# A change to a kernel

A Trainium2 kernel in raw Bass. Each change is traced through the code before it is run; then its result is given, and at the end why.

## The inputs

From the reference program:

~~~python
kernel_name = 'mk_perceiver_d4_seqx_r4_d2b91f'
~~~

The reference program's inputs, by name, type and shape:

~~~text
x: float32 [16, 64, 256]
ctx_1024: float32 [16, 256, 256]
mask_BxSxS2_ff0: float32 [16, 64, 256]
mask_BxS2_if0: int32 [16, 256]
mask_BxS2_bf0: bool [16, 256]
L0_xattn_ln_g: float32 [256]
L0_xattn_ln_b: float32 [256]
L0_xattn_cln_g: float32 [256]
L0_xattn_cln_b: float32 [256]
L0_xattn_Wq: float32 [256, 1024]
L0_xattn_Wkv: float32 [256, 128]
L0_xattn_Wout: float32 [1024, 256]
L0_xattn_W1: float32 [256, 2048]
L0_xattn_W2: float32 [1024, 256]
L0_attn_w_qkv: float32 [768, 256]
L0_attn_w_fc: float32 [256, 256]
L0_attn_b_fc: float32 [256]
L0_attn_gamma: float32 [256]
L0_attn_beta: float32 [256]
L0_ffn_gate_w: float32 [256, 8]
L0_ffn_c_fc: float32 [8, 256, 1024]
L0_ffn_fc_bias: float32 [8, 1, 1024]
L0_ffn_c_proj: float32 [8, 1024, 256]
L0_ffn_proj_bias: float32 [8, 1, 256]
L1_xattn_W: float32 [256, 256]
L1_xattn_b: float32 [256]
L1_attn_wq: float32 [256, 256]
L1_attn_wk_a: float32 [64, 256]
L1_attn_wk_b: float32 [256, 64]
L1_attn_wv_a: float32 [64, 256]
L1_attn_wv_b: float32 [256, 64]
L1_attn_wo: float32 [256, 256]
L1_ffn_ln1_w: float32 [256]
L1_ffn_ln1_b: float32 [256]
L1_ffn_w1: float32 [1024, 256]
L1_ffn_b1: float32 [1024]
L1_ffn_ln2_w: float32 [1024]
L1_ffn_ln2_b: float32 [1024]
L1_ffn_w2: float32 [256, 1024]
L1_ffn_b2: float32 [256]
L2_xattn_Wq: float32 [256, 256]
L2_xattn_bq: float32 [256]
L2_xattn_Wk: float32 [256, 256]
L2_xattn_bk: float32 [256]
L2_xattn_Wv: float32 [256, 256]
L2_xattn_bv: float32 [256]
L2_xattn_Wo: float32 [256, 256]
L2_xattn_bo: float32 [256]
L2_attn_k: float32 [2048, 256]
L2_attn_v: float32 [2048, 256]
L2_ffn_Wg: float32 [8, 256]
L2_ffn_W1: float32 [8, 256, 1024]
L2_ffn_b1: float32 [8, 1024]
L2_ffn_W2: float32 [8, 1024, 256]
L2_ffn_b2: float32 [8, 256]
L3_xattn_Wq: float32 [256, 64]
L3_xattn_bq: float32 [64]
L3_xattn_Wo: float32 [64, 256]
L3_xattn_bo: float32 [256]
L3_attn_Wi: float32 [256, 64]
L3_attn_bi: float32 [64]
L3_attn_conv_w: float32 [5, 64]
L3_attn_conv_b: float32 [64]
L3_attn_Wp: float32 [64, 64]
L3_attn_bp: float32 [64]
L3_attn_Wh: float32 [64, 3]
L3_attn_bh: float32 [3]
L3_attn_Wq: float32 [64, 64]
L3_attn_bq: float32 [64]
L3_attn_Wk: float32 [64, 64]
L3_attn_bk: float32 [64]
L3_attn_Wv: float32 [64, 64]
L3_attn_bv: float32 [64]
L3_attn_W1: float32 [256, 64]
L3_attn_b1: float32 [64]
L3_attn_W2: float32 [64, 64]
L3_attn_b2: float32 [64]
L3_attn_Wo: float32 [64, 256]
L3_attn_bo: float32 [256]
L3_ffn_Wg: float32 [8, 256]
L3_ffn_W1: float32 [8, 256, 1024]
L3_ffn_b1: float32 [8, 1024]
L3_ffn_W2: float32 [8, 1024, 256]
L3_ffn_b2: float32 [8, 256]
~~~

## The kernel

This version passes the check below. Parts that the changes do not touch are left out, as marked.

~~~python
from contextlib import ExitStack
from itertools import zip_longest
import concourse.bass as bass
from concourse import mybir
ALU = mybir.AluOpType
ACT = mybir.ActivationFunctionType
F32 = mybir.dt.float32
BF16 = mybir.dt.bfloat16
I32 = mybir.dt.int32
U32 = mybir.dt.uint32
AX = mybir.AxisListType.X
P = 128
BATCH, SEQ, KEYS, D = 16, 64, 256, 256
TOKENS = BATCH * SEQ
TILES = TOKENS // P
# ... lines 16 to 19 left out
EXPERTS, HID = 8, 1024
# ... lines 21 to 29 left out
EPS = 1e-5
# ... lines 31 to 46 left out
PARAMS_B = [
# ... lines 48 to 96 left out
def in_turn(*programs):
    for _ in zip_longest(*programs):
        pass
class Chain:
    def __init__(self, eng, sem):
        self.eng, self.sem, self.n = eng, sem, 0
    def go(self, ins):
        ins.then_inc(self.sem, 1)
        self.n += 1
    def settle(self):
        self.eng.wait_ge(self.sem, self.n)
# ... lines 108 to 142 left out
def build(nc, ctx, dram, out):
    def sb(name, shape, dt=F32):
        return ctx.enter_context(nc.sbuf_tensor(name, shape, dt))
    X = sb("X", [P, TILES, D])
    XNT_ALL = sb("XNT_all", [P, DC, TOKENS])
    CONST = sb("constants", [P, width(CONSTS)])
    PARAM = sb("params", [P, max(width(PARAMS_A), width(PARAMS_B) + width(PARAMS_E))])
# ... lines 150 to 152 left out
    REGION = sb("work", [P, 24160])
# ... lines 154 to 160 left out
    PS = ctx.enter_context(nc.psum_tensor("PS", [P, 4096], F32))
# ... lines 162 to 167 left out
    S = Signals(nc, ctx, 132)
# ... lines 169 to 190 left out
        def S(self, name):
            return S(f"lane {self.n}: {name}")
# ... lines 193 to 206 left out
    LANES = [Lane(0), Lane(1)]
# ... lines 208 to 212 left out
    def rstd_of(L, c, n, var, eps):
        v, y, w = L.var[:, 0:n], L.rstd[:, 0:n], L.tmp[:, 0:n]
        yield from c.step(nc.vector.tensor_scalar(v, var, eps, None, ALU.add))
        yield from c.step(nc.vector.tensor_scalar(y.bitcast(I32), v.bitcast(I32), 1, None, ALU.logical_shift_right))
        yield from c.step(nc.vector.tensor_scalar(y.bitcast(I32), y.bitcast(I32), -1.0, float(0x5F3759DF),
                                                  ALU.mult, ALU.add))
        if n == 1:
            scale = 1.0
            for m in range(3):
                yield from c.step(nc.vector.scalar_tensor_tensor(w, y, v, y, ALU.mult, ALU.mult))
                if m < 2:
                    yield from c.step(nc.vector.scalar_tensor_tensor(y, w, -3.0 * scale * scale, y, ALU.add, ALU.mult))
                    scale *= -2.0 * scale * scale
                else:
                    yield from c.step(nc.vector.tensor_scalar(w, w, -0.5 / scale ** 3, 1.5 / scale, ALU.mult, ALU.add))
                    yield from c.step(nc.vector.tensor_tensor(y, w, y, ALU.mult))
            return
        for _ in range(3):
            yield from c.step(nc.vector.tensor_tensor(w, y, y, ALU.mult))
            yield from c.step(nc.vector.scalar_tensor_tensor(w, w, -0.5, v, ALU.mult, ALU.mult))
            yield from c.step(nc.vector.scalar_tensor_tensor(y, w, 1.5, y, ALU.add, ALU.mult))
    def statistics(L, c, sources):
        for j, src in enumerate(sources):
            wide = src.shape[1]
            chunks = max(1, wide // 512)
            for k in range(chunks):
                c.go(nc.vector.bn_stats(L.stats[:, j, k, :], src[:, k * wide // chunks:(k + 1) * wide // chunks]))
        yield
        c.settle()
        for j in range(len(sources)):
            c.go(nc.vector.bn_aggr(L.mv[:, j, :], L.stats[:, j, 0:chunks, :].rearrange("p k s -> p (k s)")))
        yield
        c.settle()
# ... lines 246 to 249 left out
    def affine_norm(L, c, sources, g, b, twice=False):
        n = len(sources)
        yield from statistics(L, c, [src for src, _ in sources])
        yield from rstd_of(L, c, n, L.mv[:, 0:n, 1], EPS)
        if twice:
            yield from c.step(nc.vector.tensor_copy(L.one[6][:], L.rstd[:, 0:1]))
            yield from c.step(nc.vector.tensor_scalar(L.mv[:, 0, 1:2], L.mv[:, 0, 1:2], L.one[6][:], L.one[6][:],
                                                      ALU.mult, ALU.mult))
            yield from rstd_of(L, c, 1, L.mv[:, 0:1, 1], EPS)
            yield from c.step(nc.vector.tensor_tensor(L.rstd[:, 0:1], L.rstd[:, 0:1], L.one[6][:], ALU.mult))
        for j, (src, dst) in enumerate(sources):
            c.go(nc.vector.scalar_tensor_tensor(dst, src, L.mv[:, j, 0:1], g, ALU.subtract, ALU.mult))
        yield
        c.settle()
        for j, (_, dst) in enumerate(sources):
            c.go(nc.vector.scalar_tensor_tensor(dst, dst, L.rstd[:, j:j + 1], b, ALU.mult, ALU.add))
        yield
        c.settle()
# ... lines 268 to 325 left out
    def attention_vector(L, dve, c, tag, nk, mask, after=None):
# ... lines 327 to 329 left out
        def masked_maximum(u):
# ... lines 331 to 333 left out
            if mask is not None:
                sm = half(L.SM, u, n * nk).rearrange("p (h k) -> p h k", k=nk)
# ... lines 336 to 349 left out
    def attention_scalar(L, act, tag, nk, mask, after=None, ones=True):
# ... lines 351 to 409 left out
    class AllTiles:
        mean_var = sb("mean_var_all", [P, TILES, 2])
        bn = sb("bn_stats_all", [P, TILES, 6])
        var, rstd, tmp, rstd_once = (sb(f"{x}_all", [P, TILES]) for x in ("var", "rstd", "newton", "rstd_once"))
    def norm_all_vector(c, twice=False, g=None, b=None):
        c.settle()
        for t in range(TILES):
            c.go(nc.vector.bn_aggr(AllTiles.mean_var[:, t, :], AllTiles.bn[:, t, :]))
        c.settle()
        var, once = AllTiles.mean_var[:, :, 1], AllTiles.rstd_once[:]
        in_turn(rstd_of(AllTiles, c, TILES, var, EPS))
        if twice:
            c.do(nc.vector.tensor_copy(once, AllTiles.rstd[:]))
            c.do(nc.vector.tensor_tensor(var, var, once, ALU.mult))
            c.do(nc.vector.tensor_tensor(var, var, once, ALU.mult))
            in_turn(rstd_of(AllTiles, c, TILES, var, EPS))
            c.do(nc.vector.tensor_tensor(AllTiles.rstd[:], AllTiles.rstd[:], once, ALU.mult))
        if g is not None:
            for t in range(TILES):
                c.go(nc.vector.scalar_tensor_tensor(XN_ALL[:, t, :], X[:, t, :], AllTiles.mean_var[:, t, 0:1], g,
                                                    ALU.subtract, ALU.mult))
            c.settle()
            for t in range(TILES):
                nc.vector.scalar_tensor_tensor(XN_ALL[:, t, :], XN_ALL[:, t, :], AllTiles.rstd[:, t:t + 1], b,
                                               ALU.mult, ALU.add).then_inc(S("x normed"), 1)
            return
        for t in range(TILES):
            nc.vector.tensor_scalar(XN_ALL[:, t, :], X[:, t, :], AllTiles.mean_var[:, t, 0:1],
                                    AllTiles.rstd[:, t:t + 1], ALU.subtract, ALU.mult).then_inc(S("x normed"), 1)
    def norm_all_tensor(pe):
        for t in range(TILES):
# ... lines 441 to 443 left out
            for q in range(DC):
                last = nc.tensor.transpose(PS[:, t % 4 * 512 + q * P:t % 4 * 512 + (q + 1) * P],
                                           XN_ALL[:, t, q * P:(q + 1) * P], ident)
            last.then_inc(S("x turned"), 1)
    def norm_all_scalar(act):
        for t in range(TILES):
            act.wait_ge(S("x turned"), t + 1)
            nc.scalar.copy(XNT_ALL[:, :, t * P:(t + 1) * P],
                           PS[:, t % 4 * 512:t % 4 * 512 + D].rearrange("p (c t) -> p c t", t=P)).then_inc(S("xT out"), 1)
# ... lines 453 to 474 left out
    def lanes_block(load, vector, scalar, tensor):
        with nc.Block(no_gpsimd_drain=True) as block:
            @block.sync
            def _(sp):
                in_turn(*(tiles_of(L, load, sp) for L in LANES))
            @block.vector
            def _(dve):
                in_turn(*(tiles_of(L, vector, dve, Chain(dve, L.S("vector"))) for L in LANES))
            @block.scalar
            def _(act):
                in_turn(*(tiles_of(L, scalar, act) for L in LANES))
            @block.tensor
            def _(pe):
                in_turn(*(tiles_of(L, tensor, pe) for L in LANES))
        end()
    A = views(PARAM, PARAMS_A)
    with nc.Block(no_gpsimd_drain=True) as block:
        @block.sync
        def _(sp):
            sp.dma_start(X[:], dram["x"]).then_inc(S("loaded"), 16)
            sp.dma_start(CONST[:], dram["consts"]).then_inc(S("loaded"), 16)
            for n, (at, end_) in enumerate(zip(CUTS_OF_A, CUTS_OF_A[1:])):
                sp.dma_start(PARAM[:, at:end_], dram["params_a"][:, at:end_]).then_inc(A_LOADED[n], 16)
        @block.vector
        def _(dve):
# ... lines 500 to 503 left out
            for t in range(TILES):
                c.go(nc.vector.bn_stats(AllTiles.bn[:, t, :], X[:, t, :]))
# ... lines 506 to 509 left out
            c.go(nc.vector.tensor_scalar(COUNTING[:], PS[:, 3584:3584 + P], -1.0, None, ALU.add))
# ... lines 511 to 513 left out
        def _(pe):
            pe.wait_ge(S("loaded"), 32)
            nc.tensor.matmul(PS[:, 3584:3584 + P], K["ones"], K["tri"], start=True, stop=True).then_inc(S("counting"), 1)
# ... lines 517 to 521 left out
    GROUPS, GROUP = 2, TILES // 2
    def bank(n):
        return PS[:, 512 * n:512 * n + 512]
    SCORES, TURNS, MIXES, SIDE = [bank(0), bank(1)], [bank(2), bank(3)], [bank(4), bank(5)], [bank(6), bank(7)]
    class Group:
        def __init__(self, g):
            cut = slice(GROUP * g, GROUP * (g + 1))
            self.tiles = range(GROUP * g, GROUP * (g + 1))
            self.cols = cut
            self.var, self.rstd, self.tmp, self.once = (x[:, cut] for x in (AllTiles.var, AllTiles.rstd, AllTiles.tmp,
                                                                            AllTiles.rstd_once))
            self.tokens = slice(GROUP * P * g, GROUP * P * (g + 1))
    GROUPS_OF_TILES = [Group(g) for g in range(GROUPS)]
# ... lines 535 to 542 left out
    def group_rstd(c, g, twice=False):
        group = GROUPS_OF_TILES[g]
        c.settle()
        for t in group.tiles:
            c.go(nc.vector.bn_aggr(AllTiles.mean_var[:, t, :], AllTiles.bn[:, t, :]))
        c.settle()
        var = AllTiles.mean_var[:, group.cols, 1]
        in_turn(rstd_of(group, c, GROUP, var, EPS))
        if twice:
            c.do(nc.vector.tensor_copy(group.once, group.rstd))
            c.do(nc.vector.tensor_tensor(var, var, group.once, ALU.mult))
            c.do(nc.vector.tensor_tensor(var, var, group.once, ALU.mult))
            in_turn(rstd_of(group, c, GROUP, var, EPS))
            c.do(nc.vector.tensor_tensor(group.rstd, group.rstd, group.once, ALU.mult))
    work = Work(REGION)
    QTA = work(2 * TILES, 8, SEQ)
    KTA, VALUES_A = work(TILES, 2 * KEYS), work(4 * TILES, 64)
# ... lines 560 to 567 left out
    MASKS = [x.rearrange("p (b k) -> p b k", k=KEYS) for x in TANH]
    late = Work(REGION)
    XNA, QKT, V256 = late(TILES, D), late(4, TOKENS), late(TILES, D)
    SMZ, PRZ = late(TILES, SEQ), late(TILES, SEQ)
# ... lines 572 to 574 left out
    def a2_load(sp):
# ... lines 576 to 583 left out
        for t in range(TILES):
            sp.wait_ge(S("gated"), 2 * TILES)
            if t >= 2:
                sp.wait_ge(S("l0x masked"), PAIRS * (t - 1))
            sp.dma_start(MASKS[t % 2].rearrange("p b k -> p (b k)"), stacked("mask_f", t)).then_inc(S(f"mask {t % 2}"), 16)
# ... lines 589 to 600 left out
    def a2_vector(dve):
        c = Chain(dve, S("vector"))
        def norm_ctx(t):
            dve.wait_ge(S(f"ctx {t % 2}"), 16 * (t // 2 + 1))
            in_turn(affine_norm(LANES[0], c, [(CTX[t % 2][:, j, :], CTX[t % 2][:, j, :]) for j in range(4)],
                                A["l0x_cln_g"], A["l0x_cln_b"]))
            nc.vector.tensor_copy(LANES[0].one[7][:], K["ones"][:, 0:1]).then_inc(S("ctx normed"), 1)
# ... lines 608 to 614 left out
        def add_ffn(t):
            dve.wait_ge(S("ffn"), t + 1)
            nc.vector.tensor_tensor(X[:, t, :], X[:, t, :], SIDE[0][:, 0:D], ALU.add).then_inc(S("ffn x"), 1)
# ... lines 618 to 626 left out
        def maximum(u):
            t = u // PAIRS
            if u % PAIRS == 0:
                dve.wait_ge(S(f"mask {t % 2}"), 16 * (t // 2 + 1))
            if u == 0:
                dve.wait_ge(S("ffn"), TILES)
                dve.wait_ge(S("l0x v"), TILES)
            dve.wait_ge(S("l0x scores"), u + 1)
            if u >= 2:
# ... lines 636 to 642 stand in the diff
            nc.vector.tensor_scalar(MAXES_A[u % 2], MAXES_A[u % 2], -1.0, None, ALU.mult).then_inc(S("l0x max"), 1)
        def divide(t, r):
            dve.wait_ge(S("l0x mixed"), PAIRS * t + 4 * (r + 1))
            c.do(nc.vector.reciprocal(RECS_A[r], SUMS_A[t % 2][:, 8 * r:8 * r + 8]))
            if t:
                dve.wait_ge(S("l0x o turned"), 2 * (t - 1) + r + 1)
            nc.vector.tensor_tensor(OOA[r].rearrange("p (m d) -> p m d", d=64), MIXES[r].rearrange("p (m d) -> p m d", d=64),
                                    RECS_A[r].unsqueeze(2).broadcast_to([P, 8, 64]), ALU.mult).then_inc(S("l0x o"), 1)
        def add_attention(t):
            dve.wait_ge(S("l0x half y"), 2 * t + 2)
            nc.vector.tensor_tensor(X[:, t, :], X[:, t, :], SIDE[1][:, 0:D], ALU.add).then_inc(S("l0x x"), 1)
            dve.wait_ge(S("l0x x"), t + 1)
            c.go(nc.vector.bn_stats(AllTiles.bn[:, t, :], X[:, t, :]))
        def norm_for_l0a(g):
# ... lines 657 to 659 left out
            for t in GROUPS_OF_TILES[g].tiles:
                nc.vector.tensor_scalar(XNA[:, t, :], X[:, t, :], AllTiles.mean_var[:, t, 0:1], AllTiles.rstd[:, t:t + 1],
                                        ALU.subtract, ALU.mult).then_inc(S("l0a normed"), 1)
# ... lines 663 to 675 left out
        def weights_of_l0a(g):
            cols = GROUPS_OF_TILES[g].cols
            sm, pr, ps = (x[:, cols, :] for x in (SMZ, PRZ, bank(g).rearrange("p (t k) -> p t k", k=SEQ)))
            wide = lambda x: x[:, cols].unsqueeze(2).broadcast_to([P, GROUP, SEQ])
            dve.wait_ge(S("l0a scores"), g + 1)
            c.do(nc.vector.tensor_reduce(MAXES_Z[:, cols], ps, AX, ALU.max))
            nc.vector.tensor_tensor(sm, ps, wide(MAXES_Z), ALU.subtract).then_inc(S("l0a max"), 1)
# ... lines 683 to 687 left out
            for t in GROUPS_OF_TILES[g].tiles:
# ... lines 689 to 691 left out
        def add_l0a(g):
            tiles = GROUPS_OF_TILES[g].tiles
            for t in tiles:
# ... lines 695 to 697 left out
                    .then_inc(S("l0a added"), 1)
            dve.wait_ge(S("l0a added"), GROUP * (g + 1))
            for t in tiles:
                c.go(nc.vector.tensor_tensor(XNA[:, t, :], XNA[:, t, :], A["l0a_bfc"], ALU.add))
            c.settle()
# ... lines 703 to 708 stand in the diff
        add_l0a(1)
        c.settle()
    def a2_scalar(act):
        def keep_queries(g):
            for h in range(8):
# ... lines 714 to 749 left out
        def exps(u):
# ... lines 751 to 756 left out
            for r in range(2):
                cut, n = slice(r * KEYS, (r + 1) * KEYS), 8 * (p // 4) + 4 * r + p % 4
# ... lines 759 to 786 left out
        def keep_qkv(g):
# ... lines 788 to 791 left out
            for n in range(2):
                act.wait_ge(S("l0a v"), 2 * g + n + 1)
                t = GROUP * g + 2 * n
# ... lines 795 to 807 left out
    def a2_tensor(pe):
# ... lines 809 to 870 left out
                down(t - 1)
            keys(t)
            values(t)
        turn_hidden(TILES - 1)
        down(TILES - 1)
# ... lines 876 to 885 stand in the diff
        def turn(u):
            pe.wait_ge(S("l0x probs"), 2 * u + 2)
            if u >= 2:
                pe.wait_ge(S("l0x probsT"), u - 1)
            for i in range(4):
# ... lines 891 to 943 left out
        def turn_normed(g):
            for t in GROUPS_OF_TILES[g].tiles:
                pe.wait_ge(S("l0a normed"), t + 1)
            for i in range(DC):
                free.wait(i)
                for n, t in enumerate(GROUPS_OF_TILES[g].tiles):
# ... lines 950 to 952 left out
        def qkv(g):
# ... lines 954 to 960 left out
            for n in range(2):
                free.wait(n)
                for m in range(2):
                    t = GROUP * g + 2 * n + m
# ... lines 965 to 969 left out
            for n, t in enumerate(GROUPS_OF_TILES[g].tiles):
# ... lines 971 to 975 left out
            for n in range(2):
                pe.wait_ge(S("l0a vs"), 2 * g + n + 1)
                t = GROUP * g + 2 * n
# ... lines 979 to 1026 left out
    def experts(layer, turn, capacity, softmax_first, early_params=(), late_params=None, side=None, ahead=None, store_output=False):
# ... lines 1028 to 1071 left out
        def fetch_rows(sp, n):
            for u, (at, m) in enumerate(parts):
# ... lines 1074 to 1085 left out
        with nc.Block(no_gpsimd_drain=True) as block:
            @block.sync
            def _(sp):
# ... lines 1089 to 1106 left out
                for n in range(by_products):
                    for u, (at, m) in enumerate(parts):
# ... lines 1109 to 1138 left out
                if store_output:
                    for t in range(TILES):
                        sp.wait_ge(S("weighted"), t + 1)
                        sp.dma_start(out[:, t, :], X[:, t, :]).then_inc(S("stored"), 16)
                    sp.wait_ge(S("stored"), 16 * TILES)
            @block.gpsimd
            def _(pool):
# ... lines 1146 to 1148 left out
                for n in range(2 * TILES):
                    if n == TILES:
                        pool.wait_ge(S("second names"), 1)
                    nc.gpsimd.indirect_dma_start(slots_in[:, :], bass.IndirectOffsetOnAxis(ap=SLOT_TO[:, n:n + 1], axis=0),
                                                 XN_ROWS[:, n % TILES, :], None).then_inc(SCATTERED, 16)
                for n in range(blocks):
                    for u, (at, m) in enumerate(parts):
# ... lines 1156 to 1160 left out
            def _(pe):
# ... lines 1162 to 1181 left out
                def turn_slots(n):
# ... lines 1183 to 1185 left out
                    for u, (at, m) in enumerate(parts):
# ... lines 1187 to 1217 left out
                def turn_y(n):
# ... lines 1219 to 1221 left out
                    for u, (at, m) in enumerate(parts):
# ... lines 1223 to 1278 left out
                keep_down(blocks - 1)
                if not store_output:
                    for t in range(TILES):
                        keep_x(t, TILES)
            @block.vector
            def _(dve):
# ... lines 1285 to 1292 stand in the diff
                    nc.vector.tensor_copy(NAMES_OF[:, n_parts - 1, :], PAD_NAMES[:, 0:blocks]).then_inc(S("no names"), 1)
                    c.go(nc.vector.tensor_copy(XN_NAMES, CHOICE_NAMES[:, 0:TILES]))
                    for at in range(0, size, P):
                        m = min(P, size - at)
                        c.go(nc.vector.tensor_scalar(IOTA[:, at:at + m], COUNTING[:, 0:m], float(at), None, ALU.add))
                    dve.wait_ge(S("logits"), TILES)
                    c.do(nc.vector.tensor_copy(LG.rearrange("p t e -> p (t e)"), LOGITS))
                    values = LG
                    if softmax_first:
                        c.do(nc.vector.tensor_reduce(A8, LG, AX, ALU.max))
                        nc.vector.tensor_tensor(VALUES, LG, wide(A8), ALU.subtract).then_inc(S("to exp"), 1)
# ... lines 1304 to 1310 left out
                    c.settle()
                    for t in range(TILES):
                        c.go(nc.vector.max_index(INDEX[:, t, :].bitcast(U32), TOP[:, t, :], values[:, t, :]))
                    c.settle()
# ... lines 1315 to 1320 left out
                    c.settle()
                    nc.vector.tensor_copy(RECS2[:, 0:1], CHOICE[:, 0, 0:1]).then_inc(S("choices"), 1)
                    if softmax_first:
                        for k in range(2):
                            c.go(nc.vector.tensor_copy(W[:, k * TILES:(k + 1) * TILES], TOP[:, :, k]))
                        c.settle()
                    else:
                        nc.vector.tensor_tensor(A8, TOP[:, :, 1], TOP[:, :, 0], ALU.subtract).then_inc(S("to exp"), 1)
# ... lines 1329 to 1335 left out
                    c.settle()
                    sums, next_sums = WITHIN, RANK
                    for d in (1, 2, 4, 8):
# ... lines 1339 to 1341 left out
                        c.settle()
# ... lines 1343 to 1348 left out
                    else:
# ... lines 1350 to 1357 left out
                        c.do(nc.vector.tensor_tensor(BASE, UP_TO, BLOCKS_OF, ALU.subtract))
# ... lines 1359 to 1367 left out
                    c.settle()
# ... lines 1369 to 1385 left out
                    nc.vector.tensor_copy(XN_NAMES, CHOICE_NAMES[:, TILES:2 * TILES]).then_inc(S("second names"), 1)
                def keep_names(n, names):
                    for u, (at, m) in enumerate(parts):
# ... lines 1389 to 1395 left out
                def keep_y(n):
                    if n < by_products:
                        dve.wait_ge(S("names of slots"), 16 * n_parts * by_products)
                        keep_names(n, lambda u, m: NAMES_FIRST[0:m, n, u:u + 1])
                        c.settle()
                    if n >= 2:
                        dve.wait_ge(Y_STORED[n % 2], stored_before[n % 2] + 16 * n_parts * (n // 2))
                    for u, (at, m) in enumerate(parts):
                        dve.wait_ge(S("y turned"), n * n_parts + max(u + 1, 2))
                        nc.vector.tensor_tensor(Y[n % 2][0:m, u, :], y_at(u, m), B2[n % 3][0:m, :], ALU.add).then_inc(S("y"), 1)
                def add_choice(t, k):
# ... lines 1407 to 1410 left out
                    nc.vector.scalar_tensor_tensor(X[:, t, :], FETCHED[:, t, k, :], WEIGHT[:, k * TILES + t:k * TILES + t + 1],
                                                   X[:, t, :], ALU.mult, ALU.add)\
                        .then_inc(S("weighted" if k else "half weighted"), 1)
                def statistics_of(t):
                    if not store_output:
                        dve.wait_ge(S("weighted"), t + 1)
                        c.go(nc.vector.bn_stats(AllTiles.bn[:, t, :], X[:, t, :]))
# ... lines 1418 to 1428 left out
                c.settle()
                for g, group in enumerate(GROUPS_OF_TILES):
                    for n, t in enumerate(group.tiles):
# ... lines 1432 to 1439 left out
                    if not store_output:
                        group_rstd(c, g)
                        for t in group.tiles:
                            nc.vector.tensor_scalar(XN_ALL[:, t, :], X[:, t, :], AllTiles.mean_var[:, t, 0:1],
                                                    AllTiles.rstd[:, t:t + 1], ALU.subtract, ALU.mult).then_inc(S("x normed"), 1)
# ... lines 1445 to 1447 left out
    B = views(PARAM, PARAMS_B)
    WKB = sb("l1a_wkb_rotated", [64, D])
    class BesideL0Experts(NoSideWork):
# ... lines 1451 to 1453 left out
        def vector_first(self, dve, c):
            c.go(nc.vector.tensor_copy(IDB[:], ident))
            dve.wait_ge(S("bitnet"), 16)
            for n, w in enumerate(self.w):
# ... lines 1458 to 1463 left out
        def vector_then(self, dve, c):
            dve.wait_ge(S("abs sums"), 1)
            nc.vector.tensor_scalar(WSCALE[:], bank(4)[:, 0:2], 1.0 / (D * HID), EPS, ALU.mult, ALU.max)\
# ... lines 1467 to 1471 left out
            for n, (w, q) in enumerate(zip(self.w, (W1Q[:], W2Q[:]))):
# ... lines 1473 to 1476 left out
        def rotate_tensor(self, pe):
            pe.wait_ge(PARAMS_LOADED, 16)
            for j in range(DC):
                for m in range(DC):
                    nc.tensor.matmul(bank(0)[:, m * D + j * P:m * D + (j + 1) * P], B["l1a_wq"][:, j, m * P:(m + 1) * P],
                                     K["rope"][:, j, :], start=True, stop=True)
                last = nc.tensor.matmul(bank(1)[0:64, j * P:(j + 1) * P], B["l1a_wkb"][:, j, :],
                                        K["rope"][:, j, :], start=True, stop=True)
            last.then_inc(S("rotated"), 1)
        def rotate_vector(self, dve, c):
            dve.wait_ge(S("rotated"), 1)
            c.go(nc.vector.tensor_copy(B["l1a_wq"].rearrange("p c n -> p (c n)"), bank(0)))
            c.do(nc.vector.tensor_copy(WKB[:], bank(1)[0:64, 0:D]))
    UNITS = 2 * TILES
    UP = [PS[:, 0:1024], PS[:, 1024:2048]]
# ... lines 1492 to 1494 left out
    HIDDEN = [REGION[:, n * HID:(n + 1) * HID] for n in range(TILES)]
# ... lines 1496 to 1502 left out
    SM, PR, PT = ([work(512), work(512)] for _ in range(3))
# ... lines 1504 to 1519 left out
    def b2_pool(pool):
# ... lines 1521 to 1535 left out
        for u in range(UNITS):
# ... lines 1537 to 1539 left out
            if u % 2 == 0:
                nc.gpsimd.tensor_tensor(X[:, u // 2, :], X[:, u // 2, :], B["l1x_b"], ALU.add).then_inc(S("l1x biased"), 1)
        for u in range(UNITS):
# ... lines 1543 to 1545 left out
            if t % GROUP == 0:
                pool.wait_ge(S("l1a k"), 2 * (t // GROUP) + blk + 1)
# ... lines 1548 to 1550 left out
        for t in range(TILES):
            pool.wait_ge(S("l1f q1"), t + 1)
            nc.gpsimd.tensor_tensor(X[:, t, :], X[:, t, :], B["l1f_b2"], ALU.add).then_inc(S("l1f biased"), 1)
    class Stream:
        def __init__(self, tag, scale, biased):
            self.tag, self.scale, self.biased = tag, scale, biased
        def S(self, name):
            return S(f"{self.tag} {name}")
        def maximum(self, dve, c, u):
            ps, sm = (x[u % 2].rearrange("p (h k) -> p h k", k=SEQ) for x in (SCORES, SM))
# ... lines 1561 to 1564 left out
            nc.vector.tensor_tensor(sm, ps, MAXES[u % 2].unsqueeze(2).broadcast_to([P, 8, SEQ]), ALU.subtract)\
# ... lines 1566 to 1575 left out
        def residual(self, dve, c, t):
# ... lines 1577 to 1579 left out
            nc.vector.tensor_tensor(X[:, t, :], X[:, t, :], SIDE[1][:, 0:D], ALU.add).then_inc(self.S("x"), 1)
            dve.wait_ge(self.S("x"), t + 1)
            c.go(nc.vector.bn_stats(AllTiles.bn[:, t, :], X[:, t, :]))
# ... lines 1583 to 1666 left out
    def bits_scale(c, n, cols, weight_scale):
        c.settle()
        c.do(nc.vector.tensor_scalar(CLAMPED[n][:, cols], LARGEST[n][:, cols], EPS, None, ALU.max))
# ... lines 1670 to 1672 left out
    def b2_vector(dve):
# ... lines 1674 to 1678 left out
        c.settle()
        nc.vector.tensor_tensor(CAUSAL, PADDED, K["causal"].unsqueeze(1).broadcast_to([P, TILES, SEQ]), ALU.add)\
            .then_inc(S("causal"), 1)
        def norm_for_l1a(g):
            group_rstd(c, g)
            for t in GROUPS_OF_TILES[g].tiles:
                nc.vector.tensor_scalar(XNB[:, t, :], X[:, t, :], AllTiles.mean_var[:, t, 0:1], AllTiles.rstd[:, t:t + 1],
                                        ALU.subtract, ALU.mult).then_inc(S("l1a normed"), 1)
        L1X.vector(dve, c, lambda u: None, norm_for_l1a)
        def quantized_norm(g):
            group = GROUPS_OF_TILES[g]
            group_rstd(c, g, twice=True)
            for t in group.tiles:
                c.go(nc.vector.scalar_tensor_tensor(XNB[:, t, :], X[:, t, :], AllTiles.mean_var[:, t, 0:1], B["l1f_ln1_w"],
                                                    ALU.subtract, ALU.mult))
            c.settle()
            for t in group.tiles:
                c.go(nc.vector.scalar_tensor_tensor(XNB[:, t, :], XNB[:, t, :], AllTiles.rstd[:, t:t + 1], B["l1f_ln1_b"],
                                                    ALU.mult, ALU.add))
            c.settle()
            for t in group.tiles:
                c.go(nc.vector.tensor_reduce(LARGEST[0][:, t:t + 1], XNB[:, t, :], AX, ALU.max, apply_absolute_value=True))
            c.do(bits_scale(c, 0, group.cols, WSCALE[:, 0:1]))
            for t in group.tiles:
                c.go(nc.vector.tensor_scalar(XNB[:, t, :], XNB[:, t, :], TO_BITS[0][:, t:t + 1], ROUND, ALU.mult, ALU.add))
            c.settle()
            for t in group.tiles:
                c.go(nc.vector.tensor_scalar(XNB[:, t, :], XNB[:, t, :], -ROUND, -128.0, ALU.add, ALU.max))
            c.settle()
            for t in group.tiles:
                nc.vector.tensor_scalar(Q1[t], XNB[:, t, :], 127.0, None, ALU.min).then_inc(S("l1f q1"), 1)
        L1A.vector(dve, c, lambda u: None, quantized_norm)
        dve.wait_ge(S("l1a scores"), UNITS)
        for t in range(TILES):
            dve.wait_ge(S("l1f up"), t + 1)
            nc.vector.scalar_tensor_tensor(HIDDEN[t], UP[t % 2], BACK[0][:, t:t + 1], B["l1f_b1"], ALU.mult, ALU.add)\
                .then_inc(S("l1f hidden"), 1)
# ... lines 1716 to 1722 stand in the diff
                c.go(nc.vector.tensor_reduce(LARGEST[1][:, t:t + 1], HIDDEN[t], AX, ALU.max, apply_absolute_value=True))
            bits_scale(c, 1, group.cols, WSCALE[:, 1:2]).then_inc(S("l1f q2 to scale"), 1)
        def clip_hidden(g):
            for t in GROUPS_OF_TILES[g].tiles:
                dve.wait_ge(S("l1f q2 scaled"), t + 1)
                nc.vector.tensor_scalar(HIDDEN[t], HIDDEN[t], ROUND - 128.0, ROUND + 127.0, ALU.max, ALU.min)\
                    .then_inc(S("l1f q2 clipped"), 1)
        def add_down(g):
            for t in GROUPS_OF_TILES[g].tiles:
                dve.wait_ge(S("l1f y"), t + 1)
# ... lines 1733 to 1742 stand in the diff
        add_down(1)
    JOBS = ("ka", "va", "k0", "k1", "q0", "q1", "v0", "v1")
    def b2_scalar(act):
        def keep_job(g, j):
            if j == 0:
# ... lines 1748 to 1757 left out
            else:
                for s in range(2):
                    t = GROUP * g + 2 * n
# ... lines 1761 to 1776 left out
        for t in range(TILES):
# ... lines 1778 to 1780 left out
            nc.scalar.activation(HIDDEN[t], HIDDEN[t], ACT.Gelu).then_inc(S("l1f gelu"), 1)
# ... lines 1782 to 1786 left out
        for g, group in enumerate(GROUPS_OF_TILES):
            act.wait_ge(S("l1f q2 to scale"), g + 1)
            for t in group.tiles:
                nc.scalar.activation(HIDDEN[t], HIDDEN[t], ACT.Identity, bias=K["round"][:, 0:1], scale=TO_BITS[1][:, t:t + 1])\
                    .then_inc(S("l1f q2 scaled"), 1)
            for n, t in enumerate(group.tiles):
# ... lines 1793 to 1795 left out
                nc.scalar.activation(Q2[t % 2], HIDDEN[t], ACT.Identity, bias=K["round"][:, 1:2]).then_inc(S("l1f q2"), 1)
                if n:
                    keep_q2(t - 1)
            keep_q2(group.tiles[-1])
    def b2_tensor(pe):
        free = Free(pe)
        def scores_of_l1x(u):
# ... lines 1803 to 1808 left out
            ps = SCORES[u % 2]
# ... lines 1810 to 1820 left out
        L1X.tensor(pe, free, scores_of_l1x, B["l1x_w"], values_of_l1x)
        def turn_normed(g):
            for t in GROUPS_OF_TILES[g].tiles:
                pe.wait_ge(S("l1a normed"), t + 1)
            for i in range(DC):
                free.wait(i)
                for n, t in enumerate(GROUPS_OF_TILES[g].tiles):
# ... lines 1828 to 1830 left out
        def job(g, j):
# ... lines 1832 to 1838 left out
            if j < 2:
                last = product(SIDE[n][0:64, :], lambda i: B[("l1a_wka", "l1a_wva")[j]][:, i, :], xnT, DC)
                free.until(n, S("l1a latents"), 2 * g + n + 1)
            elif kind == "q":
                last = product(SIDE[n], lambda i: B["l1a_wq"][:, i, n * P:(n + 1) * P], xnT, DC)
# ... lines 1844 to 1848 left out
            else:
                pe.wait_ge(S("l1a latents"), 2 * g + 2)
                wvb = B["l1a_wvb"].rearrange("k (p s d) -> k s p d", s=2, d=DH)
                for m in range(4):
                    at = (GROUP * g + 2 * n) * P + SEQ * m
# ... lines 1854 to 1861 left out
        def scores_of_l1a(u):
            t, blk = u // 2, u % 2
            pe.wait_ge(S("l1a keys"), 2 * u + 2)
            pe.wait_ge(S("l1a q"), 2 * (t // GROUP) + blk + 1)
            if u >= 2:
                pe.wait_ge(S("l1a max"), u - 1)
            for b in range(2):
                last = nc.tensor.matmul(SCORES[u % 2][SEQ * b:SEQ * (b + 1), :],
# ... lines 1870 to 1880 left out
        L1A.tensor(pe, free, scores_of_l1a, B["l1a_wo"], next_job)
# ... lines 1882 to 1939 left out
    KEYMASK = [work(2, KEYS), work(2, KEYS)]
    RAW_B = work(TILES * 2 * KEYS // 4).bitcast(dram["mask_b"].dtype).rearrange("p (t k) -> p t k", k=2 * KEYS)
# ... lines 1942 to 1945 left out
    SQUARES, LENGTH = work(4), LANES[0]
    UNITS_E = TILES * PAIRS
    def e2_load(sp):
        sp.dma_start(RAW_B, dram["mask_b"].rearrange("(t p) k -> p t k", p=P)).then_inc(S("mask"), 16)
# ... lines 1950 to 1953 left out
    def e2_pool(pool):
        for n in range(2):
            nc.gpsimd.memset(VALUES[n], 1.0).then_inc(S("ones"), 1)
        pool.wait_ge(S("mask"), 16)
        for t in range(TILES):
            if t >= 2:
                pool.wait_ge(S("l2x masked"), PAIRS * (t - 1))
            nc.gpsimd.tensor_scalar(KEYMASK[t % 2].rearrange("p b k -> p (b k)"), RAW_B[:, t, :], -1e9, None, ALU.mult)\
                .then_inc(S("l2x keymask"), 1)
            for blk in range(DC):
                pool.wait_ge(S("l2x q"), DC * (t // GROUP) + blk + 1)
# ... lines 1965 to 1972 left out
    def e2_vector(dve):
        c = Chain(dve, S("vector"))
        for t in range(TILES):
            c.go(nc.vector.bn_stats(AllTiles.bn[:, t, :], X[:, t, :]))
        def norm(g, tag):
            group_rstd(c, g)
            for t in GROUPS_OF_TILES[g].tiles:
                nc.vector.tensor_scalar(XNE[:, t, :], X[:, t, :], AllTiles.mean_var[:, t, 0:1], AllTiles.rstd[:, t:t + 1],
                                        ALU.subtract, ALU.mult).then_inc(S(tag + " normed"), 1)
# ... lines 1982 to 1992 left out
        def maximum(u):
# ... lines 1994 to 1999 left out
            sm = SM2[u % 2].rearrange("p (b k) -> p b k", k=KEYS)
            nc.vector.tensor_tensor(sm, SCORES[u % 2].rearrange("p (b k) -> p b k", k=KEYS), KEYMASK[t % 2], ALU.add)\
                .then_inc(S("l2x masked"), 1)
            dve.wait_ge(S("l2x masked"), u + 1)
            c.do(nc.vector.tensor_reduce(MAXES2[u % 2], sm, AX, ALU.max))
# ... lines 2005 to 2012 left out
                                    RECS_E[t % 2].unsqueeze(2).broadcast_to([P, HEADS, DH]), ALU.mult)\
                .then_inc(S("l2x o"), 1)
        def add(t, tag, ps, bias):
            dve.wait_ge(S(tag + " y"), t + 1)
            nc.vector.tensor_tensor(X[:, t, :], X[:, t, :], ps, ALU.add).then_inc(S(tag + " x"), 1)
# ... lines 2018 to 2024 stand in the diff
        norm(1, "l2x")
        for u in range(UNITS_E + PAIRS):
            t, r = u // PAIRS, u % PAIRS
            if u < UNITS_E:
                maximum(u)
# ... lines 2030 to 2040 left out
        for t in range(TILES):
            dve.wait_ge(S("l2a squares"), 4 * (t + 1))
            c.do(nc.vector.tensor_reduce(LENGTH.one[0][:], SQUARES, AX, ALU.add))
            in_turn(rstd_of(LENGTH, c, 1, LENGTH.one[0][:], 0.0))
            if t:
                dve.wait_ge(S("l2a gelu"), 4 * t)
            nc.vector.tensor_scalar(LENGTH.one[4][:], LENGTH.rstd[:, 0:1], 2048.0 ** 0.5, None, ALU.mult)\
# ... lines 2048 to 2056 left out
    def e2_scalar(act):
# ... lines 2058 to 2066 left out
        def exps(u):
# ... lines 2068 to 2070 left out
            for b in range(2):
                cut = slice(b * KEYS, (b + 1) * KEYS)
# ... lines 2073 to 2120 left out
    def e2_tensor(pe):
# ... lines 2122 to 2136 left out
        def turn_normed(g, tag, to):
            for t in GROUPS_OF_TILES[g].tiles:
                pe.wait_ge(S(tag + " normed"), t + 1)
            for i in range(DC):
# ... lines 2141 to 2144 left out
                for n, t in enumerate(GROUPS_OF_TILES[g].tiles):
# ... lines 2146 to 2156 left out
        def scores(u):
# ... lines 2158 to 2161 left out
            if u >= 2:
                pe.wait_ge(S("l2x masked"), u - 1)
            for b in range(2):
                at = 8 * (2 * (p // 4) + b) + 2 * (p % 4)
                last = nc.tensor.matmul(SCORES[u % 2][:, b * KEYS:(b + 1) * KEYS],
                                        QUERIES_APART[t % 2][:, at:at + 2, :].rearrange("p h t -> p (h t)"),
                                        KT2[t % 2][:, p // 4, b * KEYS:(b + 1) * KEYS], start=True, stop=True)
# ... lines 2169 to 2289 left out
    PR3, PT3 = ([work(KEYS), work(KEYS)] for _ in range(2))
# ... lines 2291 to 2294 left out
    class Recurrence:
        def __init__(self, g):
            wide = lambda: work(GROUP * P, parts=64)
# ... lines 2298 to 2301 left out
            self.SCORES, self.REST, self.WEIGHT = (work(GROUP, SEQ) for _ in range(3))
            self.TOP = work(GROUP, 8)
            self.FAR, self.SUM, self.LEAST, self.REC = (work(GROUP) for _ in range(4))
            self.banks = [bank(4 * g + n) for n in range(4)]
        def S(self, name):
            return S(f"l3a of group {self.g}: {name}")
# ... lines 2308 to 2317 left out
    def c2_pool(pool):
        for t in range(TILES):
            nc.gpsimd.tensor_tensor(X[:, t, :], X[:, t, :], C["l3x_bo"], ALU.add).then_inc(S("l3x biased"), 1)
        for t in range(TILES):
            pool.wait_ge(S("l3a normed"), t + 1)
            nc.gpsimd.tensor_tensor(X[:, t, :], X[:, t, :], C["l3a_bo"], ALU.add).then_inc(S("l3a biased"), 1)
            pool.wait_ge(S("l3a biased"), t + 1)
            nc.gpsimd.tensor_tensor(X[:, t, :], X[:, t, :], XNC[:, t, :], ALU.add).then_inc(S("l3a passed on"), 1)
    def c2_vector(dve):
# ... lines 2327 to 2333 left out
        for u in range(LAST):
            t = u - 1
            if 0 <= t < TILES:
# ... lines 2337 to 2341 left out
                c.do(nc.vector.tensor_reduce(MAXES3[:, t:t + 1], bank(3 + t % 2)[:, 0:KEYS], AX, ALU.max))
# ... lines 2343 to 2354 left out
            if 0 <= t < TILES:
                dve.wait_ge(S("l3x y"), t + 1)
                dve.wait_ge(S("l3x biased"), t + 1)
                nc.vector.tensor_tensor(X[:, t, :], X[:, t, :], bank(7)[:, 0:D], ALU.add).then_inc(S("l3x x"), 1)
                dve.wait_ge(S("l3x x"), t + 1)
                c.go(nc.vector.bn_stats(AllTiles.bn[:, t, :], X[:, t, :]))
        for g, group in enumerate(GROUPS_OF_TILES):
            group_rstd(c, g)
            for t in group.tiles:
                nc.vector.tensor_scalar(XNC[:, t, :], X[:, t, :], AllTiles.mean_var[:, t, 0:1], AllTiles.rstd[:, t:t + 1],
                                        ALU.subtract, ALU.mult).then_inc(S("l3a normed"), 1)
        c.settle()
        in_turn(*(recurrence_vector(R, dve, Chain(dve, R.S("vector"))) for R in RECURRENCES))
    def recurrence_vector(R, dve, c):
        wide = lambda x: x.unsqueeze(2).broadcast_to([P, GROUP, SEQ])
        for step in range(2):
# ... lines 2371 to 2379 left out
            scores = R.banks[0][:, 0:GROUP * SEQ].rearrange("p (t k) -> p t k", k=SEQ)
            nc.vector.scalar_tensor_tensor(R.SCORES, scores, STATE ** -0.5, K["strict"].unsqueeze(1).broadcast_to([P, GROUP, SEQ]),
# ... lines 2382 to 2384 left out
            for n in range(GROUP):
                c.go(nc.vector.max(R.TOP[:, n, :], R.SCORES[:, n, :]))
            yield
            c.settle()
            nc.vector.tensor_scalar(R.FAR, R.TOP[:, :, 0], FAR / 10, -1.0, ALU.max, ALU.mult).then_inc(R.S("max"), 1)
            for n in range(GROUP):
                c.go(nc.vector.match_replace(R.REST[:, n, :], R.TOP[:, n, :], R.SCORES[:, n, :], TAKEN))
            yield
            c.settle()
            yield from c.step(nc.vector.tensor_scalar(R.REST, R.REST, TAKEN / 10, None, ALU.is_lt))
            dve.wait_ge(R.S("exp"), GROUP * (step + 1))
# ... lines 2396 to 2411 left out
            dve.wait_ge(R.S("updated"), step + 1)
        for n, t in enumerate(R.group.tiles):
            yield
            if n % 2 == 0:
                dve.wait_ge(R.S("y"), n // 2 + 1)
# ... lines 2417 to 2422 stand in the diff
            nc.scalar.activation(QT3[:, group.tokens], bank(5 + g)[0:64, :], ACT.Identity, bias=C["l3x_bqc"])\
                .then_inc(S("l3x qT"), 1)
        for u in range(LAST):
            if u < TILES:
                act.wait_ge(S("l3x k"), u + 1)
# ... lines 2428 to 2431 left out
            if 0 <= t < TILES:
# ... lines 2433 to 2435 left out
                nc.scalar.copy(PT3[t % 2], bank(5)[:, 0:KEYS]).then_inc(S("l3x probsT"), 1)
            t = u - 1
            if 0 <= t < TILES:
# ... lines 2439 to 2441 left out
                nc.scalar.activation(PR3[t % 2], bank(3 + t % 2)[:, 0:KEYS], ACT.Exp, bias=MAXES3[:, t:t + 1], scale=D ** -0.5,
# ... lines 2443 to 2449 left out
        for g, group in enumerate(GROUPS_OF_TILES):
# ... lines 2451 to 2455 left out
        in_turn(*(recurrence_scalar(R, act) for R in RECURRENCES))
    def recurrence_scalar(R, act):
# ... lines 2458 to 2460 left out
        for step in range(2):
# ... lines 2462 to 2471 left out
            for n in range(GROUP):
                nc.scalar.activation(R.WEIGHT[:, n, :], R.SCORES[:, n, :], ACT.Exp, bias=R.FAR[:, n:n + 1])\
# ... lines 2474 to 2483 left out
    def c2_tensor(pe):
# ... lines 2485 to 2489 left out
        for g, group in enumerate(GROUPS_OF_TILES):
# ... lines 2491 to 2493 left out
        for u in range(LAST):
# ... lines 2495 to 2502 left out
            if 0 <= t < TILES:
# ... lines 2504 to 2509 left out
                pe.wait_ge(S("l3x qT"), t // GROUP + 1)
                free.wait(3 + t % 2)
                for b in range(2):
                    last = nc.tensor.matmul(bank(3 + t % 2)[SEQ * b:SEQ * (b + 1), 0:KEYS],
                                            QT3[:, t * P + SEQ * b:t * P + SEQ * (b + 1)],
                                            KT3[t % 2][:, KEYS * b:KEYS * (b + 1)], start=True, stop=True)
# ... lines 2516 to 2551 left out
        for g, group in enumerate(GROUPS_OF_TILES):
            for t in group.tiles:
                pe.wait_ge(S("l3a normed"), t + 1)
            for i in range(DC):
                for n, t in enumerate(group.tiles):
                    last = nc.tensor.transpose(bank(4 * g + i)[:, n * P:(n + 1) * P], XNC[:, t, i * P:(i + 1) * P], ident)
                last.then_inc(S("l3a x turned"), 1)
        in_turn(*(recurrence_tensor(R, pe) for R in RECURRENCES))
    def recurrence_tensor(R, pe):
# ... lines 2561 to 2565 left out
        for step in range(2):
# ... lines 2567 to 2598 left out
            for n in range(GROUP):
# ... lines 2600 to 2617 left out
        for n in range(GROUP):
# ... lines 2619 to 2762 left out
~~~

## The check

Each version is built for the chip and then run in the instruction-level simulator with its race detector on. The run must end, and the outputs must be finite and agree with the reference within bounds. A version can fail by a data race, a semaphore race, a deadlock, NaN or inf, wrong values, a read of memory that it has not written, or a refusal by the build. The simulator fills memory that was never written with NaN and refuses most reads of bytes that still belong to an earlier tile. The race detector takes semaphore waits and drains, with what follows from them, as order. Queue order serves between TensorE's matmuls and transposes, except in the row-tile case below; on another engine it does not order a compute instruction's write after an earlier compute instruction's read, whatever the distance. It also counts as data races, when nothing orders them, two engines on one PSUM bank and 32-partition quadrant, reads included; two matmuls from different row tiles of one tiling mode into one bank and quadrant; and two Pool instructions in which different Q7 cores both read or both write the same 16 partitions, the cores being counted from each operand's start partition. A wait on an engine's compute instruction covers its earlier compute instructions. Most reads of SBUF or PSUM bytes last written under another tensor's name are refused, padding included.

## Change 1, to the kernel above

~~~diff
--- before.py
+++ after.py
@@ -636,7 +636,7 @@
                 dve.wait_ge(S("l0x probs"), 2 * (u - 1))
             sm = SMA[u % 2].rearrange("p (b k) -> p b k", k=KEYS)
             mask = MASKS[t % 2][:, u % PAIRS // 4, :].unsqueeze(1).broadcast_to([P, 2, KEYS])
-            nc.vector.tensor_tensor(sm, PS[:, 0:1024].rearrange("p (r k) -> p r k", r=2)[:, :, 0:KEYS], mask, ALU.add)\
+            nc.vector.tensor_tensor(sm, PS[:, 0:1024].rearrange("p (r n k) -> p r n k", r=2, n=2)[:, :, u % 2, :], mask, ALU.add)\
                 .then_inc(S("l0x masked"), 1)
             dve.wait_ge(S("l0x masked"), u + 1)
             c.do(nc.vector.tensor_reduce(MAXES_A[u % 2], sm, AX, ALU.max))
@@ -703,6 +703,9 @@
             in_turn(affine_norm(LANES[0], c, [(XNA[:, t, :], XNA[:, t, :]) for t in tiles], A["l0a_gamma"], A["l0a_beta"]))
             for t in tiles:
                 c.go(nc.vector.tensor_tensor(X[:, t, :], X[:, t, :], XNA[:, t, :], ALU.add))
+            c.settle()
+            for t in tiles:
+                c.go(nc.vector.bn_stats(AllTiles.bn[:, t, :], X[:, t, :]))
         weights_of_l0a(0)
         weights_of_l0a(1)
         add_l0a(0)
@@ -876,10 +879,10 @@
         def scores(u):
             t, p = u // PAIRS, u % PAIRS
             b, k = p // 4, p % 4
-            if u:
-                pe.wait_ge(S("l0x masked"), u)
+            if u >= 2:
+                pe.wait_ge(S("l0x masked"), u - 1)
             for r in range(2):
-                last = nc.tensor.matmul(SCORES[r][:, 0:KEYS],
+                last = nc.tensor.matmul(SCORES[r][:, u % 2 * KEYS:(u % 2 + 1) * KEYS],
                                         QTA[64 * r:64 * r + 64, 2 * t + b, 2 * k:2 * k + 2, :].rearrange("p h t -> p (h t)"),
                                         KTA[64 * r:64 * r + 64, t, b * KEYS:(b + 1) * KEYS], start=True, stop=True)
             last.then_inc(S("l0x scores"), 1)
@@ -1285,8 +1288,6 @@
                 c = Chain(dve, S("vector"))
                 flat = lambda x: x.rearrange("p n e -> p (n e)")
                 def route():
-                    for t in range(TILES):
-                        c.go(nc.vector.bn_stats(AllTiles.bn[:, t, :], X[:, t, :]))
                     norm_all_vector(c)
                     for y in Y:
                         c.go(nc.vector.memset(y[:, n_parts - 1, :], 0.0))
@@ -1716,7 +1717,16 @@
         def norm_hidden(g):
             tiles = GROUPS_OF_TILES[g].tiles
             dve.wait_ge(S("l1f gelu"), GROUP * (g + 1))
-            in_turn(affine_norm(LANES[0], c, [(HIDDEN[t], HIDDEN[t]) for t in tiles], B["l1f_ln2_w"], B["l1f_ln2_b"]))
+            sources = [HIDDEN[t] for t in tiles]
+            in_turn(statistics(LANES[0], c, sources))
+            in_turn(rstd_of(LANES[0], c, GROUP, LANES[0].mv[:, 0:GROUP, 1], EPS))
+            yield
+            for n, x in enumerate(sources):
+                c.go(nc.vector.scalar_tensor_tensor(x, x, LANES[0].mv[:, n, 0:1], B["l1f_ln2_w"], ALU.subtract, ALU.mult))
+            c.settle()
+            for n, x in enumerate(sources):
+                c.go(nc.vector.scalar_tensor_tensor(x, x, LANES[0].rstd[:, n:n + 1], B["l1f_ln2_b"], ALU.mult, ALU.add))
+            c.settle()
         def scale_hidden(g):
             group = GROUPS_OF_TILES[g]
             for t in group.tiles:
@@ -1733,10 +1743,12 @@
                 dve.wait_ge(S("l1f biased"), t + 1)
                 nc.vector.scalar_tensor_tensor(X[:, t, :], MIXES[t % 2][:, 0:D], BACK[1][:, t:t + 1], X[:, t, :],
                                                ALU.mult, ALU.add).then_inc(S("l1f x"), 1)
-        norm_hidden(0)
+        in_turn(norm_hidden(0))
         scale_hidden(0)
-        norm_hidden(1)
+        second = norm_hidden(1)
+        next(second)
         clip_hidden(0)
+        in_turn(second)
         scale_hidden(1)
         add_down(0)
         clip_hidden(1)
@@ -2018,7 +2030,9 @@
             if bias is not None:
                 dve.wait_ge(S(tag + " x"), t + 1)
                 c.do(nc.vector.tensor_tensor(X[:, t, :], X[:, t, :], bias, ALU.add))
-                c.go(nc.vector.bn_stats(AllTiles.bn[:, t, :], X[:, t, :]))
+            else:
+                dve.wait_ge(S(tag + " x"), t + 1)
+            c.go(nc.vector.bn_stats(AllTiles.bn[:, t, :], X[:, t, :]))
         norm(0, "l2x")
         keep_values(0, 0)
         keep_values(0, 1)
@@ -2417,6 +2431,8 @@
             dve.wait_ge(S("l3a passed on"), t + 1)
             c.go(nc.vector.tensor_tensor(X[:, t, :], X[:, t, :], R.banks[n // 2][:, n % 2 * D:(n % 2 + 1) * D], ALU.add))
         c.settle()
+        for t in R.group.tiles:
+            c.go(nc.vector.bn_stats(AllTiles.bn[:, t, :], X[:, t, :]))
     def c2_scalar(act):
         for g, group in enumerate(GROUPS_OF_TILES):
             act.wait_ge(S("l3x q"), g + 1)
~~~

### Trace

1. The hunks, in order.
   - `maximum(u)`: the mask add reads half `u % 2` of PSUM banks 0 and 1 instead of always columns 0:KEYS.
   - `add_l0a`: gains a settle and four `bn_stats` into `AllTiles.bn`.
   - `scores(u)` in `a2_tensor`: writes `SCORES[r][:, u % 2 * KEYS:...]`, and its wait on "l0x masked" drops from `u` (for u≥1) to `u - 1` (for u≥2).
   - `route()`: loses its eight `bn_stats`.
   - `norm_hidden`: becomes a generator with the norm written out and one yield after the rstd.
   - Its call sites: `next(second)` and `clip_hidden(0)` now come before the scaling of group 1.
   - `add` in `e2_vector`: does `bn_stats` with or without a bias.
   - `recurrence_vector`: ends with `bn_stats` for its tiles after the settle.

2. Shapes of the mask add. `PS[:, 0:1024]` as `(r n k)` with r=2, n=2 gives k=256=KEYS, and `[:, :, u % 2, :]` is [P, 2, 256], as `sm` and the broadcast mask are. For u=1, r=0 the read covers columns 256:512 of bank 0; for r=1 it covers columns 768:1024, which is bank 1 columns 256:512. The matmul writes `SCORES[r][:, 256:512]`, the same columns. There is one PSUM operand and one SBUF operand, so it is legal for the Vector engine.

3. Is a half overwritten before it has been read? `scores(2)` writes half 0 after "l0x masked" ≥ 1, so the add of u=0 is complete. `scores(3)` waits for 2. By bytes, the double buffer is right.

4. Does `start=True` harm the other half? It clears the written bits of the whole bank, but the Trainium skill's PSUM page says that the data stays. Each score is one matmul with nothing accumulated later, so the values in the other half survive.

5. Row tiles: r=0 uses partitions 0:64 and bank 0; r=1 uses 64:128 and bank 1. Successive units put the same row tile in the same bank, so two row tiles do not meet there through this change.

6. Do the Tensor and Vector engines meet in a bank? Both halves of `SCORES[0]` lie in bank 0, and of `SCORES[1]` in bank 1; the output covers all 128 partitions. First trips:
   - `scores(0)`: no masked wait, writes half 0, "l0x scores" goes to 1.
   - `maximum(0)`: `dve.wait_ge(S("l0x scores"), 1)`, then the add reads banks 0 and 1, half 0, all four quadrants.
   - `scores(1)`: `if u >= 2` is false, so no masked wait; it writes banks 0 and 1, half 1.

   Under the old line `scores(1)` waited for "l0x masked" ≥ 1, after the add of u=0. Nothing in the printed `scores` now orders that write against the read. The columns are disjoint, but the PSUM page states that a write by TensorE and a read by VectorE in one bank and quadrant collide whatever the address, and the check counts that as a data race.

7. A middle trip, u=9: `scores(9)` waits for masked ≥ 8, which covers units 0 to 7. The add of unit 8 needs "l0x scores" ≥ 9, which `scores(8)` supplies. The add of unit 8 and the matmuls of unit 9 stay unordered by these lines. The last trip has the same distance of one unit.

8. Could another wait on the tensor queue close it? `turn(u)` waits for "l0x probs" ≥ 2u+2, which follows the exp of unit u and hence its mask add. If `turn(u - 1)` always stood before `scores(u)`, the order would follow. The driving loop is left out. The old wait for `masked ≥ u` would then have been redundant; its presence suggests that `scores(u)` is issued ahead of `turn(u - 1)`, so that the turn of the previous unit fills the softmax delay. With that order, the latest probs wait before `scores(u)` is for unit u-2, which does not cover the add of u-1.

9. Could the vector side close it? `maximum(u)` waits for "l0x scores" ≥ u+1 and "l0x probs" ≥ 2(u-1). Neither requires `scores(u+1)` to be finished, so the read is not held until after the next write.

10. `add_l0a`: the new `c.settle()` puts the X adds before the `bn_stats` reads. The earlier reader of `AllTiles.bn`, the aggregation ahead of the l0a norm, is in lines left out; `group_rstd` itself settles after its `bn_aggr`. The closing `c.settle()` in `a2_vector` covers both groups.

11. Removal in `route()`: `norm_all_vector` aggregates `AllTiles.bn` for tiles 0..7, so each caller needs fresh statistics. The l0 path gets them from `add_l0a(0)` and `add_l0a(1)`. The l2 path depends on `add` running for every tile after the final X update, and its last calls are left out. The l3 path gets tiles 0..3 and 4..7 from the two recurrences. Their last `bn_stats` have no settle, so the order rests on the block's end; `add_down(1)` likewise ends its function with unwaited writes of X that `e2_vector` reads at once. The printed lines do not define the block's end further.

12. `add`: the else branch waits for `S(tag + " x")` ≥ t+1 before reading X, and the bias branch settles through `c.do`. The operands are ordered.

13. `norm_hidden`: `in_turn` exhausts `statistics` and `rstd_of`, n=GROUP=4 picks the general branch, and the two passes match `affine_norm`. `next(second)` leaves mean and rstd of group 1 in `LANES[0]`; `clip_hidden(0)` touches only HIDDEN 0..3. Its wait "l1f q2 scaled" ≥ 1..4 depends on "l1f q2 to scale" ≥ 1, sent by `scale_hidden(0)` beforehand. The gelu wait of 8 is met before the scalar group loop begins. No cycle appears.

14. Weighing: the statistics moves and the generator have supporting lines, except for omitted callers. The half-bank buffering removes the wait that kept the Tensor write of unit u away from the Vector read of unit u-1 in banks 0 and 1, and it is met already at u=1. Only an unseen loop order could restore it. The forecast is a data race in the form of a PSUM bank conflict.

Verdict before the run: it fails with a data race (chance of passing: 6 in 100).

### Result

The version failed with a data race.

~~~text
PsumBankConflict: PSUM bank conflict (core 0): DVE READ(PS) and the earlier PE WRITE(PS) both use PSUM bank 0, partitions 0-31, and nothing orders them: the earlier instruction is PE instruction #388 and engine DVE is only synchronized with PE instructions through #387.
Prior Instruction I-2853 :  PE Matmult out=[dt.float32@PS_set+256:[[4096, 128], [1, 256]]] in=[dt.float32@work_set+8192:[[24160, 64], [1, 256]], dt.float32@work_set+128:[[24160, 64], [1, 128]]] start_tensor_calc=True stop_tensor_calc=True tile_size=(64, 128) tile_position=(0, 0) 
Current Instruction I-800 : DVE TensorTensor wait:S[signal15]>=1 out=[dt.float32@work_set+14336:[[24160, 128], [1, 512]]] in=[dt.float32@PS_set:[[4096, 128], [512, 2], [1, 256]], dt.float32@work_set+22528:[[24160, 128], [0, 2], [1, 256]]] op=AluOpType.add  update:S[signal6]++1
~~~

## Trying a fix

Step 6 found this fault. PE #388, the `r` = 0 matmul at `PS_set+256`, writes unit 1's half of bank 0; the DVE read at `PS_set` is unit 0's add, ordered only through #387. Successive units need different banks, with their two row tiles ordered.

~~~diff
--- before.py
+++ after.py
@@ -637,5 +637,5 @@
             sm = SMA[u % 2].rearrange("p (b k) -> p b k", k=KEYS)
             mask = MASKS[t % 2][:, u % PAIRS // 4, :].unsqueeze(1).broadcast_to([P, 2, KEYS])
-            nc.vector.tensor_tensor(sm, PS[:, 0:1024].rearrange("p (r n k) -> p r n k", r=2, n=2)[:, :, u % 2, :], mask, ALU.add)\
+            nc.vector.tensor_tensor(sm, SCORES[u % 2].rearrange("p (r k) -> p r k", k=KEYS), mask, ALU.add)\
                 .then_inc(S("l0x masked"), 1)
             dve.wait_ge(S("l0x masked"), u + 1)
@@ -883,7 +883,10 @@
                 pe.wait_ge(S("l0x masked"), u - 1)
             for r in range(2):
-                last = nc.tensor.matmul(SCORES[r][:, u % 2 * KEYS:(u % 2 + 1) * KEYS],
+                last = nc.tensor.matmul(SCORES[u % 2][:, r * KEYS:(r + 1) * KEYS],
                                         QTA[64 * r:64 * r + 64, 2 * t + b, 2 * k:2 * k + 2, :].rearrange("p h t -> p (h t)"),
                                         KTA[64 * r:64 * r + 64, t, b * KEYS:(b + 1) * KEYS], start=True, stop=True)
+                if r == 0:
+                    last.then_inc(S("l0x first scores"), 1)
+                    pe.wait_ge(S("l0x first scores"), u + 1)
             last.then_inc(S("l0x scores"), 1)
         def turn(u):
~~~

Unit u now fills bank `u % 2` while the add of unit u-1 reads the other; the wait for `u - 1` protects reuse after two units. Both row tiles share a bank, so `r` = 1 waits for `r` = 0. The values keep their places in `sm`. The new semaphore needs room among the 132 of `Signals`, and left-out bank users or the moved statistics may hide another fault; neither outweighs the direct cure. Chance of passing: 77 in 100.

The patched version passed the check.

The run confirms that a bank per unit, with `r` = 1 held behind `r` = 0, passes; it was not run on a chip. The patch cures the fault and keeps the change's lead of one unit. It gives up the overlap of the two row tiles within a unit. "Successive units need different banks" is too strong: changing the printed wait to `if u:` and `u` would also order them, at the cost of that lead.

## Why change 1 failed

The deciding rule is in the check and in the Trainium skill's PSUM page: TensorE and VectorE collide on one bank and quadrant whatever the address. Before the change, `if u:` with `pe.wait_ge(S("l0x masked"), u)` protected these lines.

A chip would be harmed if the two overlapped in time: the page measures a `PSUM_COLLISION` error and mostly wrong data for the colliding reader. The failing version was not run on one.

The trace in hindsight. Step 6 decided it, and step 7's middle trip recounts: at u=9 the wait is for 8, covering units 0 to 7, and the add of unit 8 stays unordered by the printed lines.

Step 8 rested on the driving loop, which is left out, and inferred its order from the old wait. The message settles the first trip: the first PE instruction past those DVE is ordered with already belongs to `scores(1)`, so no wait of a `turn(0)` closed the gap. Later trips are not shown.

Step 5's point about row tiles bears on the repair: with both tiles of a unit in one bank, the extra wait between them is what keeps the check's row-tile rule. Steps 10 and 11 rested in part on lines left out. The other hunks remain in the patched version, which passed; that settles them for the check only.

To carry over. When a PSUM buffer is split into halves and a wait between two engines that use it is loosened, check that the halves lie in different banks or quadrants, not merely in different columns, or that another wait still orders the two accesses. If the halves are then moved to separate banks, check which row tiles of one tiling mode now share a bank and quadrant, and order them with a wait or an explicit drain.
